# A change to a kernel

A Trainium2 kernel in raw Bass. Each change is traced through the code before it is run; then its result is given, and at the end why.

## The inputs

From the reference program:

~~~python
kernel_name = 'mk_flamingo_gated_d4_seqx_r8_96be85'
~~~

The reference program's inputs, by name, type and shape:

~~~text
x: float32 [4, 256, 256]
ctx_1024: float32 [4, 256, 128]
g_xattn: float32 [4]
g_ffn: float32 [4]
L0_xattn_Wq: float32 [128, 128]
L0_xattn_bq: float32 [128]
L0_xattn_Wk: float32 [128, 128]
L0_xattn_bk: float32 [128]
L0_ffn_gate_w: float32 [64, 256]
L0_ffn_w_gate: float32 [64, 256, 128]
L0_ffn_w_up: float32 [64, 256, 128]
L0_ffn_w_down: float32 [64, 128, 256]
L1_xattn_in_proj_w: float32 [256, 128]
L1_xattn_conv_w: float32 [256, 4]
L1_xattn_conv_b: float32 [256]
L1_xattn_x_proj_w: float32 [40, 256]
L1_xattn_dt_proj_w: float32 [256, 8]
L1_xattn_dt_proj_b: float32 [256]
L1_xattn_A_log: float32 [256, 16]
L1_xattn_D: float32 [256]
L1_ffn_A: float32 [64, 16, 256]
L1_ffn_B: float32 [64, 256, 16]
L1_ffn_W: float32 [256, 256]
L1_ffn_bias: float32 [256]
L2_xattn_Wq: float32 [256, 2048]
L2_xattn_Wk: float32 [128, 2048]
L2_xattn_Wv: float32 [128, 2048]
L2_xattn_Wo: float32 [2048, 256]
L2_xattn_gq: float32 [128]
L2_xattn_gk: float32 [128]
L2_ffn_Wr: float32 [8, 256]
L2_ffn_Wg: float32 [8, 176, 256]
L2_ffn_Wu: float32 [8, 176, 256]
L2_ffn_Wd: float32 [8, 256, 176]
L2_ffn_Wsg: float32 [352, 256]
L2_ffn_Wsu: float32 [352, 256]
L2_ffn_Wsd: float32 [256, 352]
L3_xattn_in_proj_w: float32 [256, 128]
L3_xattn_conv_w: float32 [256, 1, 4]
L3_xattn_conv_b: float32 [256]
L3_xattn_x_proj_w: float32 [40, 256]
L3_xattn_dt_proj_w: float32 [256, 8]
L3_xattn_dt_proj_b: float32 [256]
L3_xattn_A_log: float32 [256, 16]
L3_xattn_D: float32 [256]
L3_ffn_gate_w: float32 [32, 256]
L3_ffn_Wg: float32 [32, 256, 96]
L3_ffn_Wu: float32 [32, 256, 96]
L3_ffn_Wd: float32 [32, 96, 256]
L3_ffn_cWg: float32 [16, 256, 128]
L3_ffn_cWu: float32 [16, 256, 128]
L3_ffn_cWd: float32 [16, 128, 256]
~~~

## The kernel

This version passes the check below. Parts that the changes do not touch are left out, as marked.

~~~python
import math
from contextlib import ExitStack
import concourse.bass as bass
from concourse import mybir
F32 = mybir.dt.float32
BF16 = mybir.dt.bfloat16
I32 = mybir.dt.int32
U32 = mybir.dt.uint32
ALU = mybir.AluOpType
ACT = mybir.ActivationFunctionType
AX_X = mybir.AxisListType.X
ds = bass.ds
P = 128
B, S, D = 4, 256, 256
C = 128
T = B * S
NT = T // P
# ... lines 18 to 42 left out
def flamingo_kernel(nc, A, out):
    with ExitStack() as ctx:
# ... lines 45 to 49 left out
        bank = [ctx.enter_context(nc.psum_tensor(f"bank{i}", [P, HALF], F32)) for i in range(8)]
# ... lines 51 to 100 left out
            sp.dma_start(wqk_rows[:, 0, :], A["L0_xattn_Wq"]).then_inc(s_ld_w0, 16)
            sp.dma_start(wqk_rows[:, 1, :], A["L0_xattn_Wk"]).then_inc(s_ld_w0, 16)
            sp.dma_start(gw_rows[:, :], A["L0_ffn_gate_w"]).then_inc(s_ld_w0, 16)
            sp.dma_start(bqk[:, 0:1], A["L0_xattn_bq"].rearrange("(p a) -> p a", a=1)).then_inc(s_ld_w0, 16)
            sp.dma_start(bqk[:, 1:2], A["L0_xattn_bk"].rearrange("(p a) -> p a", a=1)).then_inc(s_ld_w0, 16)
            sp.dma_start(x[:, :, :], A["x"].rearrange("b (h p) d -> p (b h) d", p=P)).then_inc(s_ld_x, 16)
            sp.dma_start(gates[:, 0, :], A["g_xattn"].rearrange("(a n) -> a n", a=1).to_broadcast([P, LAYERS])).then_inc(s_ld_g, 16)
            sp.dma_start(gates[:, 1, :], A["g_ffn"].rearrange("(a n) -> a n", a=1).to_broadcast([P, LAYERS])).then_inc(s_ld_g, 16)
            ssm_loads_sp(sp)
        def prep_pool(pool):
            link = pool_link
            link(nc.gpsimd.memset(ident[:, :], 0.0))
            nc.gpsimd.affine_select(out=ident[:, :], in_=ident[:, :], compare_op=ALU.not_equal, fill=1.0, base=0,
                                    pattern=[[-1, P]], channel_multiplier=1).then_inc(s_const, 1)
            nc.gpsimd.memset(minus_half[:, :], -0.5).then_inc(s_const, 1)
        def prep_pe(pe, first, last_group):
            if first == 0:
                pe.wait_ge(s_const, 2)
            for n in range(first, last_group):
                blocks, dst = prep_groups[n]
                if n == 0:
                    pe.wait_ge(s_ld_ctx, 16)
                if n == 2:
                    pe.wait_ge(s_ld_w0, 16 * N_W0)
                if n == 3:
                    pe.wait_ge(s_center[0], 1)
                if n == 4:
                    pe.wait_ge(s_center[0], 2)
                    pe.wait_ge(s_ld_ssm, 16 * 18)
                    pe.wait_ge(s_yT, NT // 2)
                if n >= 2:
                    pe.wait_ge(s_prep, n - 1)
                at = 0
                for src in blocks:
                    rows = src.shape[0]
                    last = nc.tensor.transpose(bank[n % 2][0:src.shape[1], at:at + rows], src, ident[0:rows, 0:rows])
                    at += rows
                last.then_inc(s_prep_t, 1)
        def prep_act(act, first, last_group):
            for n in range(first, last_group):
                blocks, dst = prep_groups[n]
                act.wait_ge(s_prep_t, n + 1)
                nc.scalar.copy(dst, bank[n % 2][0:dst.shape[0], 0:dst.shape[1]]).then_inc(s_prep, 1)
        def gate_act(act):
            act.wait_ge(s_ld_g, 32)
            nc.scalar.activation(tanh_g[:, :, :], gates[:, :, :], ACT.Tanh).then_inc(s_gate, 1)
        s_var = sem("s_var")
        s_rstd = sem("s_rstd")
        s_y = sem("s_y")
        s_yT_t = sem("s_yT_t")
        s_yT = sem("s_yT")
        norms = {"n": 0, "t": 0}
        def norm_stats(dve, tiles, updated, count):
            dve.wait_ge(updated, count)
            for i in tiles:
                last = nc.vector.bn_stats(stats[:, i, :], x[:, i, :])
            dve_link(last)
            for j in sorted({i // 2 for i in tiles if i % 2}):
                for i in (2 * j, 2 * j + 1):
                    last = nc.vector.bn_aggr(moments[:, i, :], stats[:, i, :])
# ... lines 161 to 168 stand in the diff
                                            ALU.subtract, ALU.mult).then_inc(s_y, 1)
        def norm_pool(pool, k):
            for j in range(NT // 2):
                pool.wait_ge(s_var, NT // 2 * k + j + 1)
                nc.gpsimd.tensor_tensor(rstd[:, 2 * j:2 * j + 2], var_eps[:, 2 * j:2 * j + 2], minus_half[:, 2 * j:2 * j + 2],
                                        ALU.pow).then_inc(s_rstd, 1)
        def norm_pe(pe, k, t, use=None):
            for j in range(NT // 2):
                pe.wait_ge(s_y, NT * k + 2 * j + 2)
                m = t * NT // 2 + j
                if m >= 2:
                    pe.wait_ge(s_yT, m - 1)
                for h in range(HD):
                    for i in range(2):
                        last = nc.tensor.transpose(bank[m % 2][:, (2 * h + i) * P:(2 * h + i + 1) * P],
                                                   y[:, 2 * j + i, h * P:(h + 1) * P], ident[:, :])
                last.then_inc(s_yT_t, 1)
                if use and j:
                    pe.wait_ge(s_yT, m)
                    use(j - 1)
            if use:
                pe.wait_ge(s_yT, (t + 1) * NT // 2)
                use(NT // 2 - 1)
        def centered_dve(dve, rows):
            n = rows.shape[0]
            dve_link(nc.vector.bn_stats(stats[0:n, 0, :], rows))
            dve_link(nc.vector.bn_aggr(moments[0:n, 0, :], stats[0:n, 0, :]))
            nc.vector.tensor_scalar(rows, rows, moments[0:n, 0, 0:1], None, ALU.subtract).then_inc(s_center[0], 1)
        def rows_turn_pe(pe, b, t, banks):
            m = t * NT // 2 + b
            if m >= 2:
                pe.wait_ge(s_yT, m - 1)
            for h in range(HD):
                for i in range(2):
                    last = nc.tensor.transpose(bank[banks[b % 2]][:, (2 * h + i) * P:(2 * h + i + 1) * P],
                                               x[:, 2 * b + i, h * P:(h + 1) * P], ident[:, :])
            last.then_inc(s_yT_t, 1)
        def rows_turn_act(act, b, t, banks):
            act.wait_ge(s_yT_t, t * NT // 2 + b + 1)
            nc.scalar.copy(yT[:, :, 2 * b * P:(2 * b + 2) * P],
                           bank[banks[b % 2]][:, :].rearrange("p (h n) -> p h n", h=HD)).then_inc(s_yT, 1)
        def pair_logits(to, width, weights):
            def use(j):
                for i in (2 * j, 2 * j + 1):
                    for h in range(HD):
                        use.last = nc.tensor.matmul(to[:, i * width:(i + 1) * width], yT[:, h, i * P:(i + 1) * P],
                                                    weights[:, h, :], start=(h == 0), stop=(h == HD - 1))
            return use
        def norm_act(act, t):
            for j in range(NT // 2):
                m = t * NT // 2 + j
                act.wait_ge(s_yT_t, m + 1)
                nc.scalar.copy(yT[:, :, 2 * j * P:(2 * j + 2) * P],
                               bank[m % 2][:, :].rearrange("p (h n) -> p h n", h=HD)).then_inc(s_yT, 1)
        SSM = ("L1_xattn_", "L3_xattn_")
        DI, DS, DR, DC = 256, 16, 8, 4
        HC = DI // P
        NB = 4
        GB = DS // NB
        GROUPS = B * GB * HC
# ... lines 229 to 389 left out
        def ssm_dt_act(act, m, c, h):
            cols = slice(h * HALF, (h + 1) * HALF)
            lin, s, w = (z[:, c, cols] for z in (ssm_lin, ssm_e, ssm_w))
            if h == 0:
                nc.scalar.activation(ssm_y[:, m, :, c, :], ssm_u[:, c, :].rearrange("p (b l) -> p b l", b=B), ACT.Copy,
                                     scale=ssm_par[:, 2, m, c:c + 1])
            act.wait_ge(s_f0_const, 1)
            act.wait_ge(s_sp_e, 8 * m + 4 + 2 * c + h)
            act_link(nc.scalar.activation(s, lin, ACT.Abs))
            act_link(nc.scalar.activation(s, s, ACT.Sigmoid, scale=-1.0, bias=soft_c[:, 0:1]))
            act_link(nc.scalar.activation(w, s, ACT.Square))
            nc.scalar.activation(ssm_du[:, c, cols], w, ACT.Square, bias=soft_c[:, 1:2])
            nc.scalar.activation(ssm_delta[:, c, cols], w, ACT.Square, scale=math.sqrt(2 * SERIES),
                                 bias=soft_c[:, 2:3]).then_inc(s_sp_e, 1)
# ... lines 404 to 680 left out
        def l0x_dve(dve):
# ... lines 682 to 686 left out
            norm_dve(dve, 0)
# ... lines 688 to 984 left out
        def f0_act_eng(act):
# ... lines 986 to 1026 left out
            for n in range(PAIRS):
# ... lines 1028 to 1030 left out
                if n < 2 * HC:
                    ssm_dt_act(act, 0, n // 2, n % 2)
# ... lines 1033 to 1046 left out
        def f0_dve(dve):
            dve.wait_ge(s_l0_x, B)
            norm_dve(dve, 1)
# ... lines 1050 to 1163 left out
        s_l1_out = sem("s_l1_out")
        s_l1_x = sem("s_l1_x")
# ... lines 1166 to 1182 left out
                for src in blocks:
                    rows = src.shape[0]
                    last = nc.tensor.transpose(bank[banks[n % 2]][0:src.shape[1], at:at + rows], src, ident[0:rows, 0:rows])
                    at += rows
                last.then_inc(written[0], 1)
        def turn_act(act, groups, banks, written, copied):
            for n, (blocks, dst) in enumerate(groups):
                act.wait_ge(written[0], written[1] + n + 1)
                nc.scalar.copy(dst, bank[banks[n % 2]][0:dst.shape[0], 0:dst.shape[1]]).then_inc(copied[0], 1)
        def l1_prep_pe(pe):
            pe.wait_ge(s_l1_ld, 16 * 6)
            turn_pe(pe, l1_groups, (2, 3), (s_l1_pt, 0), (s_l1_prep, 0))
        def l1_prep_act(act):
            for n, (blocks, dst) in enumerate(l1_groups):
                act.wait_ge(s_l1_pt, n + 1)
                scaled = 4 <= n < 8
                nc.scalar.activation(dst, bank[(2, 3)[n % 2]][0:dst.shape[0], 0:dst.shape[1]], ACT.Copy,
                                     scale=1.0 / (K1 * K1) if scaled else 1.0).then_inc(s_l1_prep, 1)
        def l1_pe(pe):
            norm_pe(pe, 3, 2)
            pe.wait_ge(s_yT, 3 * NT // 2)
            pe.wait_ge(s_l1_prep, len(l1_groups))
            pe.wait_ge(s_sp_e, 12)
            pe.wait_ge(s_ones, 1)
            def vectors(i):
                if i >= 2:
                    pe.wait_ge(s_l1_mv, i - 1)
                for q in range(2):
                    for h in range(HD):
                        last = nc.tensor.matmul(bank[2 + 2 * (i % 2) + q][:, :], yT[:, h, i * P:(i + 1) * P],
                                                l1_AT[:, h, q * HALF:(q + 1) * HALF], start=(h == 0), stop=(h == HD - 1))
                last.then_inc(s_l1_vec, 1)
            vectors(0)
            vectors(1)
            for i in range(NT):
                dst = bank[i % 2][:, 0:D]
                if i >= 2:
                    pe.wait_ge(s_l1_x, i - 1)
                for h in range(HD):
                    nc.tensor.matmul(dst, yT[:, h, i * P:(i + 1) * P], l1_WT[:, h, :], start=(h == 0), stop=False)
                pe.wait_ge(s_l1_P, i + 1)
                if i:
                    pe.wait_ge(s_l1_PT, i)
                for c in range(CH):
                    last = nc.tensor.transpose(bank[6 + c // 4][:, (c % 4) * P:(c % 4 + 1) * P],
                                               l1_P[:, i % 2, c * P:(c + 1) * P], ident[:, :])
                last.then_inc(s_l1_Pt, 1)
                if i + 2 < NT:
                    vectors(i + 2)
                pe.wait_ge(s_l1_PT, i + 1)
                for c in range(CH):
                    last = nc.tensor.matmul(dst, l1_PT[:, i % 2, c * P:(c + 1) * P], l1_BT[:, c, :],
                                            start=False, stop=(c == CH - 1))
                last.then_inc(s_l1_out, 1)
        def l1_act(act):
            norm_act(act, 2)
            def squares(i):
                act.wait_ge(s_l1_vec, i + 1)
                if i:
                    act.wait_ge(s_l1_mv, i)
# ... lines 1243 to 1254 stand in the diff
                for q in range(2):
                    last = nc.scalar.copy(l1_PT[:, i % 2, q * HALF:(q + 1) * HALF], bank[6 + q][:, :])
                last.then_inc(s_l1_PT, 1)
        def l1_dve(dve):
            V = nc.vector
            dve.wait_ge(s_z_x, B)
            norm_dve(dve, 3)
            def choose(i):
                dve.wait_ge(s_l1_sq, i + 1)
                dve_link(V.tensor_reduce(l1_arrow[:, :], l1_sq.rearrange("p (a r) -> p a r", r=R1), AX_X, ALU.add))
                dve_link(V.max(l1_top[:, :], l1_arrow[:, :]))
                dve_link(V.memset(l1_top[:, K1:8], -1.0))
                dve_link(V.match_replace(l1_left[:, :], l1_top[:, :], l1_arrow[:, :], -1.0))
                if i >= 2:
                    dve.wait_ge(s_l1_P, i - 1)
                dve_link(V.tensor_tensor(l1_mask[:, i % 2, :], l1_left[:, :], l1_arrow[:, :], ALU.not_equal))
                for q in range(2):
                    half = A1 // 2
                    last = V.tensor_tensor(l1_mv[:, q * HALF:(q + 1) * HALF].rearrange("p (a r) -> p a r", r=R1),
                                           bank[2 + 2 * (i % 2) + q][:, :].rearrange("p (a r) -> p a r", r=R1),
                                           l1_mask[:, i % 2, q * half:(q + 1) * half].unsqueeze(2).to_broadcast([P, half, R1]),
                                           ALU.mult)
                last.then_inc(s_l1_mv, 1)
                dve.wait_ge(s_l1_mv, i + 1)
                V.tensor_reduce(l1_v[:, i % 2, :], l1_mv.rearrange("p (a r) -> p r a", r=R1), AX_X, ALU.add).then_inc(s_l1_v, 1)
            def add(i):
                dve.wait_ge(s_l1_out, i + 1)
                if i == 0:
                    dve.wait_ge(s_ones, 2)
                V.scalar_tensor_tensor(out=x[:, i, :], in0=bank[i % 2][:, 0:D], scalar=tanh_g[:, 1, 1:2], in1=x[:, i, :],
                                       op0=ALU.mult, op1=ALU.add).then_inc(s_l1_x, 1)
                norm_stats(dve, (i,), s_l1_x, i + 1)
            ssm_dt_dve(dve, 1, 0)
            choose(0)
            for i in range(NT):
                if i + 1 < NT:
# ... lines 1291 to 1296 stand in the diff
            pool.wait_ge(s_l1_ld, 16 * 6)
            pool.wait_ge(s_gate, 1)
            pool_link(nc.gpsimd.tensor_tensor(l1_bias[:, :], l1_bias[:, :], tanh_g[:, 1, 1:2].to_broadcast([P, D]), ALU.mult))
            pool.wait_ge(s_y, 4 * NT)
            nc.gpsimd.tensor_tensor(x[:, :, :], x[:, :, :], l1_bias[:, :].unsqueeze(1).to_broadcast([P, NT, D]),
                                    ALU.add).then_inc(s_ones, 1)
            for i in range(NT):
                pool.wait_ge(s_l1_v, i + 1)
                if i >= 2:
                    pool.wait_ge(s_l1_Pt, i - 1)
                if i < 2:
                    pool.wait_ge(s_l1_prep, len(l1_groups))
                nc.gpsimd.tensor_tensor(l1_P[:, i % 2, :].rearrange("p (a r) -> p a r", r=R1),
                                        l1_mask[:, i % 2, :].unsqueeze(2).to_broadcast([P, A1, R1]),
                                        l1_v[:, i % 2, :].unsqueeze(1).to_broadcast([P, A1, R1]),
                                        ALU.mult).then_inc(s_l1_P, 1)
        H, HB = 16, 4
        L2_SCALE_EPS = EPS * P
        at = l1_free + 2 * AR + K1 * A1
        x_wq = area(at, 2, HD * P); at += 2 * HD * P
        x_wk = area(at, 2, P); at += 2 * P
        x_wv = area(at, 2, P); at += 2 * P
        x_wo = area(at, 2, D); at += 2 * D
        x_wvT = area(at, P); at += P
        x_M = area(at, 2, D); at += 2 * D
        x_ctx = area(at, NT, C); at += NT * C
        x_kT = area(at, 2, T); at += 2 * T
        x_qT = area(at, 2, T); at += 2 * T
        x_qsq = area(at, T); at += T
        x_P = area(at, 2, TPB * S); at += 2 * TPB * S
        x_PT = area(at, 2, TPB * S); at += 2 * TPB * S
        x_OT = area(at, 2, S); at += 2 * S
        assert at <= SSM_AT, (at, SSM_AT)
        x_k = area(0, 2 * NT, P)
        x_ksq = area(2 * NT * P, NT, P)
        ssm_acc = area(3 * NT * P, HC, S)
        assert 3 * NT * P + HC * S <= l1_free + 2 * AR + K1 * A1
        x_gqk = sb("x_gqk", [P, 2])
        x_kss = sb("x_kss", [P, NT])
        x_kve = sb("x_kve", [P, NT])
        x_rk = sb("x_rk", [P, NT])
        x_qve = sb("x_qve", [P, NT])
        x_rq = sb("x_rq", [P, 2, NT])
        x_top = sb("x_top", [P, 2, TPB])
        x_nb = sb("x_nb", [P, 2, TPB])
        x_sum = sb("x_sum", [P, B, TPB])
        x_inv = sb("x_inv", [P, B, TPB])
        s_x_g = sem("s_x_g")
        s_x_gqk = sem("s_x_gqk")
        s_x_w = [sem(f"s_x_w{r}") for r in range(2)]
        s_x_wo_ld = sem("s_x_wo_ld")
        s_x_wk = [(s_f0_w[4 + r], 48 * PAIRS // WRING) for r in range(2)]
        s_x_vo = [(s_f0_w[6 + r], 48 * PAIRS // WRING) for r in range(2)]
        (s_x_K, s_x_Kc, s_x_ksq, s_x_kve, s_x_rk, s_x_khat, s_x_kt, s_x_kTc, s_x_q, s_x_qc, s_x_qsq, s_x_ss,
         s_x_qve, s_x_rq, s_x_S, s_x_top, s_x_max, s_x_exp, s_x_inv, s_x_M, s_x_Pt, s_x_PTc, s_x_O, s_x_Oc, s_x_wo,
         s_x_add) = (sem("s_x_" + n) for n in (
             "K Kc ksq kve rk khat kt kTc q qc qsq ss qve rq S top max exp inv M Pt PTc O Oc wo add").split())
        s_x_vT, s_x_vTc, s_x_Mc = (s_l0_energy, B), (s_l0_attT, B), (s_l0_attTp, B)
        s_ssm_half, s_ssm_some = (s_l0_out, B), (s_l0_att, B)
        def after(eng, sem_, value):
# ... lines 1357 to 1403 left out
        def x_pe(pe):
# ... lines 1405 to 1459 left out
                if b == 0:
                    wv_turn(h + 1, r, turns)
                    queries(h + 1, r, 1, turns)
                elif b == 1:
                    square_sums(h + 1)
                    wv_wo(h + 1, r)
                elif b == 2:
                    if not beyond(h + 2):
                        keys(h + 2, k % 2, (0, 1), i * (HB // 2) + (k + 2) // 2)
                else:
                    keys_turn(h + 1, r)
                    if not beyond(h + 2):
                        queries(h + 2, k % 2, 0, i * (HB // 2) + (k + 2) // 2)
            def scores(s, h, r, b):
                if b % 2 == 0:
                    pe.wait_ge(s_x_qc, 2 * h + b // 2 + 1)
                    pe.wait_ge(s_x_kTc, 2 * h + b // 2 + 1)
                after(pe, s_x_exp, s - 1)
                for t in range(TPB):
                    last = nc.tensor.matmul(bank[4 + b % 2][:, t * S:(t + 1) * S],
                                            x_qT[:, r, b * S + t * P:b * S + (t + 1) * P],
                                            x_kT[:, r, b * S:(b + 1) * S], start=True, stop=True)
                last.then_inc(s_x_S, 1)
            def turned(s, b):
                pe.wait_ge(s_x_exp, s + 1)
                after(pe, s_x_PTc, s)
                for j in range(TPB):
                    for i in range(TPB):
                        last = nc.tensor.transpose(bank[6][:, j * S + i * P:j * S + (i + 1) * P],
                                                   x_P[:, b % 2, i * S + j * P:i * S + (j + 1) * P], ident[:, :])
                last.then_inc(s_x_Pt, 1)
            def mixed(s, b):
                if isinstance(s, int) and s == 0:
                    pe.wait_ge(s_x_g, 48)
                pe.wait_ge(s_x_PTc, s + 1)
                after(pe, s_x_Oc, s)
                for j in range(TPB):
                    last = nc.tensor.matmul(bank[7][:, 0:S], x_ctx[:, TPB * b + j, :],
                                            x_PT[:, b % 2, j * S:(j + 1) * S], start=(j == 0), stop=(j == TPB - 1))
                last.then_inc(s_x_O, 1)
            def project_out(s, h, r, b):
                pe.wait_ge(s_x_Oc, s + 1)
                after(pe, s_x_add, s)
                if b == 0:
                    after(pe, s_x_Mc, h + 1)
                for t in range(TPB):
                    last = nc.tensor.matmul(bank[3][:, t * D:(t + 1) * D], x_OT[:, b % 2, t * P:(t + 1) * P],
                                            x_M[:, r, :], start=True, stop=True)
                last.then_inc(s_x_wo, 1)
            def step(i, k, b, ago=2):
                h = i * HB + k
                s = i * (HB * B) + (k * B + b)
                scores(s, h, k % 2, b)
                if ago >= 1:
                    turned(s - 1, (b - 1) % B)
                if ago >= 2:
                    back = b < 2
                    project_out(s - 2, h - back, (k - back) % 2, (b - 2) % B)
                piece(i, k, b)
                if ago >= 1:
# ... lines 1520 to 1525 stand in the diff
            for b in range(B):
                piece(0, -1, b)
            for h in range(H):
                for b in range(B):
                    step(h // HB, h % HB, b, ago=min(h * B + b, 2))
            end = H * B
            turned(end - 1, B - 1)
            project_out(end - 2, H - 1, (H - 1) % 2, B - 2)
            mixed(end - 1, B - 1)
            project_out(end - 1, H - 1, (H - 1) % 2, B - 1)
        def x_act(act):
            def keys_copy(g, r, banks):
                for p in range(2):
                    act.wait_ge(s_x_K, 2 * g + p + 1)
                    after(act, s_x_kt, 2 * g - 2)
                    nc.scalar.copy(x_k[:, NT * r + 4 * p:NT * r + 4 * p + 4, :],
                                   bank[banks[p]][:, :].rearrange("p (t n) -> p t n", t=4)).then_inc(s_x_Kc, 1)
            def keys_squares(g, r, n):
                act.wait_ge(s_x_Kc, 2 * g + n + 1)
                after(act, s_x_kve, g)
                for t in range(4 * n, 4 * n + 4):
                    last = nc.scalar.activation(x_ksq[:, t, :], x_k[:, NT * r + t, :], ACT.Square,
                                                accum_out=x_kss[:, t:t + 1])
                last.then_inc(s_x_ksq, 1)
            def queries_copy(g, r, n):
                act.wait_ge(s_x_q, 2 * g + n + 1)
                after(act, s_x_S, 4 * g - (4 if n else 6))
                nc.scalar.copy(x_qT[:, r, n * HALF:(n + 1) * HALF], bank[2][:, :]).then_inc(s_x_qc, 1)
                act.wait_ge(s_x_qc, 2 * g + n + 1)
                after(act, s_x_ss, g)
                nc.scalar.activation(x_qsq[:, n * HALF:(n + 1) * HALF], x_qT[:, r, n * HALF:(n + 1) * HALF],
                                     ACT.Square).then_inc(s_x_qsq, 1)
            def wv_copy(g):
                after(act, s_x_vT, g + 1)
                after(act, s_x_M, g)
                nc.scalar.copy(x_wvT, bank[0][:, 0:P]).then_inc(s_x_vTc[0], 1)
            def wv_wo_copy(g, r):
                act.wait_ge(s_x_M, g + 1)
                after(act, s_x_wo, 4 * g - 4)
                nc.scalar.activation(x_M[:, r, :], bank[1][:, 0:D], ACT.Copy,
                                     scale=tanh_g[:, 0, 2:3]).then_inc(s_x_Mc[0], 1)
            def keys_turn_copy(g, r):
                if isinstance(g, int) and g == 0:
                    act.wait_ge(s_x_gqk, 1)
                for n in range(2):
                    act.wait_ge(s_x_kt, 2 * g + n + 1)
                    after(act, s_x_S, 4 * g - 4)
                    nc.scalar.activation(x_kT[:, r, n * HALF:(n + 1) * HALF], bank[n][:, :], ACT.Copy,
                                         scale=x_gqk[:, 0:1]).then_inc(s_x_kTc, 1)
            def piece(i, k, b):
                h = i * HB + k
                r = (k + 1) % 2
                if beyond(h + 1):
                    if b < 3:
                        g_turn_act(act, b, (0, 1))
                    return
                if b == 0:
                    wv_copy(h + 1)
                    queries_copy(h + 1, r, 1)
                    if h >= 0 if isinstance(h, int) else True:
                        keys_squares(h + 1, r, 1)
                elif b == 1:
                    wv_wo_copy(h + 1, r)
                elif b == 2:
                    if not beyond(h + 2):
                        keys_copy(h + 2, k % 2, (0, 1))
                else:
                    keys_turn_copy(h + 1, r)
                    if not beyond(h + 2):
                        queries_copy(h + 2, k % 2, 0)
                        keys_squares(h + 2, k % 2, 0)
            def turned_copy(s, b):
                act.wait_ge(s_x_Pt, s + 1)
                after(act, s_x_O, s - 1)
                nc.scalar.copy(x_PT[:, b % 2, :], bank[6][:, :]).then_inc(s_x_PTc, 1)
            def step(i, k, b, first=False):
                s = i * (HB * B) + (k * B + b)
                if not first:
                    turned_copy(s - 1, (b - 1) % B)
                act.wait_ge(s_x_max, s + 1)
                after(act, s_x_Pt, s - 1)
                for t in range(TPB):
                    last = nc.scalar.activation(x_P[:, b % 2, t * S:(t + 1) * S], bank[4 + b % 2][:, t * S:(t + 1) * S], ACT.Exp,
                                                bias=x_nb[:, b % 2, t:t + 1], scale=x_rq[:, k % 2, TPB * b + t:TPB * b + t + 1],
                                                accum_out=x_sum[:, b, t:t + 1])
                last.then_inc(s_x_exp, 1)
                piece(i, k, b)
                if b == 1:
                    ssm_act(act, 1, *x_group(i * HB + k))
            keys_copy(0, 0, (4, 5))
            keys_squares(0, 0, 0)
            keys_squares(0, 0, 1)
            norm_act(act, 3)
            queries_copy(0, 0, 0)
            for b in range(B):
                piece(0, -1, b)
            for h in range(H):
                for b in range(B):
                    step(h // HB, h % HB, b, first=(h == 0 and b == 0))
# ... lines 1625 to 1631 stand in the diff
                dve.wait_ge(s_x_ksq, 2 * g + 2)
                after(dve, s_x_rk, g)
                V.tensor_scalar(x_kve[:, :], x_kss[:, :], 1.0 / P, EPS, ALU.mult, ALU.add).then_inc(s_x_kve, 1)
            def qrms(g):
                dve.wait_ge(s_x_ss, g + 1)
                after(dve, s_x_rq, g)
                V.tensor_scalar(x_qve[:, :], bank[2][:, 0:NT], L2_SCALE_EPS, None, ALU.add).then_inc(s_x_qve, 1)
            def inverse(s, b):
                dve.wait_ge(s_x_exp, s + 1)
                V.reciprocal(x_inv[:, b, :], x_sum[:, b, :]).then_inc(s_x_inv, 1)
            def mixed_copy(s, b):
                dve.wait_ge(s_x_O, s + 1)
                after(dve, s_x_wo, s - 1)
                V.tensor_copy(x_OT[:, b % 2, :], bank[7][:, 0:S]).then_inc(s_x_Oc, 1)
            def add(s, b):
                dve.wait_ge(s_x_wo, s + 1)
                dve.wait_ge(s_x_inv, s + 1)
                after(dve, s_x_add, s)
                for t in range(TPB):
                    row = x[:, TPB * b + t, :]
                    last = V.scalar_tensor_tensor(out=row, in0=bank[3][:, t * D:(t + 1) * D], scalar=x_inv[:, b, t:t + 1], in1=row,
                                                  op0=ALU.mult, op1=ALU.add)
                last.then_inc(s_x_add, 1)
            def step(i, k, b, ago=2):
                h = i * HB + k
                s = i * (HB * B) + (k * B + b)
                par = b % 2
                if b == 0:
                    dve.wait_ge(s_x_rq, h + 1)
                dve.wait_ge(s_x_S, s + 1)
                after(dve, s_x_exp, s - 1)
                V.tensor_reduce(x_top[:, par, :], bank[4 + par][:, :].rearrange("p (t n) -> p t n", t=TPB), AX_X, ALU.max,
                                negate=True).then_inc(s_x_top, 1)
                dve.wait_ge(s_x_top, s + 1)
                for t in range(TPB):
                    last = V.tensor_scalar(x_nb[:, par, t:t + 1], x_top[:, par, t:t + 1],
                                           x_rq[:, k % 2, TPB * b + t:TPB * b + t + 1], None, ALU.mult)
                last.then_inc(s_x_max, 1)
                if ago >= 1:
                    inverse(s - 1, (b - 1) % B)
                if b == 2:
                    ssm_in_product(dve, 1, *x_group(h))
                elif b == 3:
                    ssm_scan(dve, 1, *x_group(h))
                if ago >= 2:
                    add(s - 2, (b - 2) % B)
                if b == 1 and not beyond(h + 1):
                    krms(h + 1)
                if b == 2 and not beyond(h + 1):
                    qrms(h + 1)
                if b == 1 and h and x_group(h)[1] == 0:
                    ssm_out_dve(dve, 1, x_group(h)[0] - 1)
                if ago >= 1:
                    mixed_copy(s - 1, (b - 1) % B)
            krms(0)
            qrms(0)
            ssm_dt_done(dve)
            for h in range(H):
                for b in range(B):
                    step(h // HB, h % HB, b, ago=min(h * B + b, 2))
            end = H * B
            norm_stats(dve, range(0, TPB), s_x_add, end - 3)
            norm_stats(dve, range(TPB, 2 * TPB), s_x_add, end - 2)
            inverse(end - 1, B - 1)
# ... lines 1696 to 1701 stand in the diff
            def krms(g, r):
                pool.wait_ge(s_x_kve, g + 1)
                after(pool, s_x_khat, g)
                nc.gpsimd.tensor_tensor(x_rk[:, :], x_kve[:, :], minus_half[:, :], ALU.pow).then_inc(s_x_rk, 1)
                pool.wait_ge(s_x_rk, g + 1)
                rows = x_k[:, NT * r:NT * (r + 1), :]
                nc.gpsimd.tensor_tensor(rows, rows, x_rk[:, :].unsqueeze(2).to_broadcast([P, NT, P]),
                                        ALU.mult).then_inc(s_x_khat, 1)
            def qrms(g, r):
                pool.wait_ge(s_x_qve, g + 1)
                after(pool, s_x_exp, 4 * g - 4)
                nc.gpsimd.tensor_tensor(x_rq[:, r, :], x_qve[:, :], minus_half[:, :], ALU.pow).then_inc(s_x_rq, 1)
            def head(i, k, final=False):
                h = i * HB + k
                if not final:
                    krms(h + 1, (k + 1) % 2)
                    qrms(h + 1, (k + 1) % 2)
                ssm_out_pool(pool, 1, *x_group(h))
            krms(0, 0)
            qrms(0, 0)
            for h in range(H):
                head(h // HB, h % HB, final=(h == H - 1))
        E2, F2, FS2, K2 = 8, 176, 352, 2
        RC = E2 * F2 // P
        g_rows = [P] * RC + [min(P, FS2 - i * P) for i in range(-(-FS2 // P))]
        GC = len(g_rows)
        g_T = area(0, 3, 3 * D)
        g_raw = area(l1_free, 3, 3 * D)
        at = l1_free + 3 * 3 * D
        g_wbc = area(at, 3, T); at += 3 * T
        g_sg = area(at, 2, HALF); at += 2 * HALF
        g_m = area(at, HALF); at += HALF
        g_hT = area(at, 4, HALF); at += 4 * HALF
        assert 3 * 3 * D <= 3 * NT * P and at <= SSM_AT
        g_p = sb("g_p", [P, NT, E2])
        g_top = sb("g_top", [P, NT])
        g_sum = sb("g_sum", [P, NT])
        g_best = sb("g_best", [P, NT, 8])
        g_idx = sb("g_idx", [P, NT, 8], U32)
        g_idxf = sb("g_idxf", [P, NT, 8])
        g_eq = sb("g_eq", [P, NT, 2, E2])
        g_w = sb("g_w", [P, NT, E2])
        g_wT = ssm_y[0:E2, 0, :, :, :].rearrange(
            "p b c l -> p (b c l)")[:, 0:T]
        w_rows = nc.dram_tensor("w_rows", [E2, T], F32, kind="Internal").ap()
        def wait(eng, signal, value):
            eng.wait_ge(signal[0], signal[1] + value)
        s_g_pt = (s_l1_pt, len(l1_groups))
        s_g_prep = (s_l1_prep, len(l1_groups))
        s_g_logit = (s_l1_vec, NT)
        s_g_exp = (s_l1_mv, NT)
        s_g_top = (s_l1_sq, NT)
        s_g_w = (s_l1_v, NT)
        s_g_wt = (s_l1_Pt, NT)
        s_g_wT = (s_l1_PT, NT)
        s_g_rows = (s_x_g, 48)
        s_g_gu = (s_l1_P, NT)
        s_g_sg = (s_x_ksq, 2 * H)
        s_g_h = (s_x_Kc, 2 * H)
        s_g_d = (s_l1_out, NT)
        s_g_x = (s_l1_x, NT)
# ... lines 1763 to 1867 left out
                n, k = g_steps[t]
                rows = g_rows[g_order[k]]
                wait(pe, s_g_prep, max(k + 1, *(j + 1 for j in range(GC) if j < SH or g_turn_at(j) <= t - 2)))
                if t >= 2:
                    wait(pe, s_g_h, t - 1)
                for w in range(2):
                    for h in range(HD):
                        at = (2 * w + h) * rows
                        last = nc.tensor.matmul(bank[2 * (t % 2) + w][0:rows, :], g_T[:, k % 3, at:at + rows],
                                                yT[:, h, n * HALF:(n + 1) * HALF], start=(h == 0), stop=(h == HD - 1))
                last.then_inc(s_g_gu[0], 1)
            def down(t):
                n, k = g_steps[t]
                rows = g_rows[g_order[k]]
                wait(pe, s_g_h, t + 1)
                for i in range(NT // 2):
                    last = nc.tensor.matmul(bank[4 + 2 * n + i // 2][:, i % 2 * D:(i % 2 + 1) * D],
                                            g_hT[0:rows, t % 4, i * P:(i + 1) * P], g_T[0:rows, k % 3, 2 * D:3 * D],
                                            start=(k == 0 and i % 2 == 0), stop=(k == GC - 1),
                                            skip_group_check=True)
                last.then_inc(s_g_d[0], 1)
            gate_up(0)
            for t in range(STEPS):
                if t + 1 < STEPS:
                    gate_up(t + 1)
                for k in range(SH, GC):
                    if g_turn_at(k) == t:
                        wait(pe, s_g_h, t + 1)
                        g_turn_pe(pe, k, (2 * (t % 2), 2 * (t % 2) + 1))
                if t == SH:
                    wait(pe, s_g_wT, 2)
                down(t)
                if t == SH - 1:
                    wait(pe, s_g_w, 1)
                    for q in range(2):
                        for i in range(4):
                            last = nc.tensor.transpose(bank[6 + q][0:E2, i * P:(i + 1) * P], g_w[:, 4 * q + i, :], ident[:, :])
                    last.then_inc(s_g_wt[0], 1)
        def g_act(act):
            norm_act(act, 4)
            wait(act, s_g_top, 1)
            nc.scalar.activation(g_p[:, :, :], g_p[:, :, :], ACT.Exp).then_inc(s_g_exp[0], 1)
            for t in range(STEPS):
                rows = g_rows[g_order[g_steps[t][1]]]
                wait(act, s_g_gu, t + 1)
                if t >= 2:
                    wait(act, s_g_h, t - 1)
                nc.scalar.activation(g_sg[0:rows, t % 2, :], bank[2 * (t % 2)][0:rows, :], ACT.Silu).then_inc(s_g_sg[0], 1)
                for k in range(SH, GC):
                    if g_turn_at(k) == t - 1:
                        g_turn_act(act, k, (2 * ((t - 1) % 2), 2 * ((t - 1) % 2) + 1))
                if t == SH:
                    wait(act, s_g_wt, 1)
                    for q in range(2):
                        nc.scalar.copy(g_wT[:, q * HALF:(q + 1) * HALF], bank[6 + q][0:E2, :]).then_inc(s_g_wT[0], 1)
                for what, q in (g_work[t + 1] if t + 1 < STEPS else []):
                    if what == "product":
                        ssm_act(act, 1, *g_group(q))
        def g_pool(pool):
            for q in range(XG, GROUPS):
                ssm_out_pool(pool, 1, *g_group(q))
# ... lines 1929 to 1935 stand in the diff
            V.tensor_tensor(g_p[:, :, :], logits, g_top[:, :].unsqueeze(2).to_broadcast([P, NT, E2]),
                            ALU.subtract).then_inc(s_g_top[0], 1)
            ssm_out_dve(dve, 1, g_group(XG)[0] - 1)
            wait(dve, s_g_exp, 1)
            dve_link(V.tensor_reduce(g_sum[:, :], g_p[:, :, :], AX_X, ALU.add))
            dve_link(V.reciprocal(g_sum[:, :], g_sum[:, :]))
            dve_link(V.tensor_tensor(g_p[:, :, :], g_p[:, :, :], g_sum[:, :].unsqueeze(2).to_broadcast([P, NT, E2]), ALU.mult))
            for i in range(NT):
                last = V.max(g_best[:, i, :], g_p[:, i, :])
            dve_link(last)
            for i in range(NT):
                last = V.max_index(g_idx[:, i, :], g_best[:, i, :], g_p[:, i, :])
            dve_link(last)
            dve_link(V.tensor_copy(g_idxf[:, :, :], g_idx[:, :, :]))
            for i in range(NT):
                last = V.tensor_tensor(g_eq[:, i, :, :], iota_e[:, 0:E2].unsqueeze(1).to_broadcast([P, K2, E2]),
                                       g_idxf[:, i, 0:K2].unsqueeze(2).to_broadcast([P, K2, E2]), ALU.is_equal)
            dve_link(last)
            dve_link(V.tensor_tensor(g_w[:, :, :], g_eq[:, :, 0, :], g_eq[:, :, 1, :], ALU.add))
            V.tensor_tensor(g_w[:, :, :], g_w[:, :, :], g_p[:, :, :], ALU.mult).then_inc(s_g_w[0], 1)
            def add(n):
                wait(dve, s_g_d, STEPS - 1 + n)
                for i in range(2):
                    rows = x[:, 4 * n + 2 * i:4 * n + 2 * i + 2, :].rearrange("p a n -> p (a n)")
                    V.scalar_tensor_tensor(out=rows, in0=bank[4 + 2 * n + i][:, :], scalar=tanh_g[:, 1, 2:3], in1=rows,
                                           op0=ALU.mult, op1=ALU.add).then_inc(s_g_x[0], 1)
                norm_stats(dve, range(4 * n, 4 * n + 4), s_g_x[0], s_g_x[1] + 2 * n + 2)
            for t in range(STEPS):
                n, k = g_steps[t]
                rows = g_rows[g_order[k]]
                wait(dve, s_g_sg, t + 1)
                if t >= 4:
                    wait(dve, s_g_d, t - 3)
                if t:
                    wait(dve, s_g_h, t)
                h = g_hT[0:rows, t % 4, :]
                if k < SH:
                    V.tensor_tensor(h, g_sg[0:rows, t % 2, :], bank[2 * (t % 2) + 1][0:rows, :], ALU.mult).then_inc(s_g_h[0], 1)
                else:
                    m = k - SH
                    if n == 0:
                        wait(dve, s_g_bc[m % 3], 16 * g_bc_count(m))
                    dve_link(V.tensor_tensor(g_m, g_sg[:, t % 2, :], bank[2 * (t % 2) + 1][:, :], ALU.mult))
                    V.tensor_tensor(h, g_m, g_wbc[:, m % 3, n * HALF:(n + 1) * HALF], ALU.mult).then_inc(s_g_h[0], 1)
                for what, q in g_work[t]:
                    if what == "product":
                        ssm_in_product(dve, 1, *g_group(q))
                    else:
                        ssm_scan(dve, 1, *g_group(q))
                    b, j = g_group(q)
                    if what == "scan" and j == HC - 1 and b > g_group(XG)[0]:
                        ssm_out_dve(dve, 1, b - 1)
                if t == g_last + 2:
                    ssm_out_dve(dve, 1, B - 1)
            add(0)
            add(1)
        E3, F3, K3, GROUP3 = 32, 96, 4, 2
        E3S, F3S, SMALL = E3 // GROUP3, 128, 0.05
        FULL = T * K3 // P
        TILES = FULL + E3
# ... lines 1996 to 2288 left out
        def e_dve(dve):
            V = nc.vector
            dve.wait_ge(s_z_x, 2 * B)
            norm_dve(dve, 7)
# ... lines 2293 to 2432 left out
        def _(act):
# ... lines 2434 to 2444 left out
            for h in range(2):
                ssm_dt_act(act, 1, 0, h)
# ... lines 2447 to 2495 left out
~~~

## The check

Each version is built for the chip and then run in the instruction-level simulator with its race detector on. The run must end, and the outputs must be finite and agree with the reference within bounds. A version can fail by a data race, a semaphore race, a deadlock, NaN or inf, wrong values, a read of memory that it has not written, or a refusal by the build. The simulator fills memory that was never written with NaN and refuses most reads of bytes that still belong to an earlier tile.

## Change 1, to the kernel above

~~~diff
--- before.py
+++ after.py
@@ -161,8 +161,8 @@
                 dve_link(last)
                 nc.vector.tensor_scalar(var_eps[:, 2 * j:2 * j + 2], moments[:, 2 * j:2 * j + 2, 1], EPS, None,
                                         ALU.add).then_inc(s_var, 1)
-        def norm_dve(dve, k):
-            for j in range(NT // 2):
+        def norm_dve(dve, k, pairs=range(NT // 2)):
+            for j in pairs:
                 dve.wait_ge(s_rstd, NT // 2 * k + j + 1)
                 for i in (2 * j, 2 * j + 1):
                     nc.vector.tensor_scalar(y[:, i, :], x[:, i, :], moments[:, i, 0:1], rstd[:, i:i + 1],
@@ -1243,12 +1243,13 @@
                 for q in range(2):
                     last = nc.scalar.activation(l1_sq[:, q * HALF:(q + 1) * HALF], bank[2 + 2 * (i % 2) + q][:, :], ACT.Square)
                 last.then_inc(s_l1_sq, 1)
-            for h in range(2):
-                ssm_dt_act(act, 1, 1, h)
             squares(0)
+            ssm_dt_act(act, 1, 1, 0)
             for i in range(NT):
                 if i + 1 < NT:
                     squares(i + 1)
+                if i == 0:
+                    ssm_dt_act(act, 1, 1, 1)
                 act.wait_ge(s_l1_Pt, i + 1)
                 if i >= 2:
                     act.wait_ge(s_l1_out, i - 1)
@@ -1291,6 +1292,8 @@
                     choose(i + 1)
                 if i == 0:
                     ssm_dt_dve(dve, 1, 1)
+                if i == NT - 1:
+                    norm_dve(dve, 4, range(B - 1))
                 add(i)
         def l1_pool(pool):
             nc.gpsimd.memset(ones_col[:, :], 1.0).then_inc(s_ones, 1)
@@ -1520,6 +1523,7 @@
                     mixed(s - 1, (b - 1) % B)
             pe.wait_ge(s_l1_mv, NT)
             keys(0, 0, (4, 5), 0)
+            pe.wait_ge(s_l1_x, NT)
             norm_pe(pe, 4, 3)
             pe.wait_ge(s_yT, 4 * NT // 2)
             queries(0, 0, 0, 0)
@@ -1625,7 +1629,7 @@
             turned_copy(H * B - 1, B - 1)
         def x_dve(dve):
             V = nc.vector
-            norm_dve(dve, 4)
+            norm_dve(dve, 4, (B - 1,))
             dve.wait_ge(s_x_g, 48)
             V.tensor_tensor(x_gqk[:, 0:1], x_gqk[:, 0:1], x_gqk[:, 1:2], ALU.mult).then_inc(s_x_gqk, 1)
             def krms(g):
@@ -1696,6 +1700,7 @@
             add(end - 2, B - 2)
             norm_stats(dve, range(2 * TPB, 3 * TPB), s_x_add, end - 1)
             mixed_copy(end - 1, B - 1)
+            norm_dve(dve, 5, range(B - 2))
             add(end - 1, B - 1)
             norm_stats(dve, range(3 * TPB, 4 * TPB), s_x_add, end)
         def x_pool(pool):
@@ -1929,7 +1934,7 @@
         def g_dve(dve):
             V = nc.vector
             dve.wait_ge(s_x_add, H * B)
-            norm_dve(dve, 5)
+            norm_dve(dve, 5, range(B - 2, B))
             wait(dve, s_g_logit, 1)
             logits = bank[6][:, 0:NT * E2].rearrange("p (i e) -> p i e", i=NT)
             dve_link(V.tensor_reduce(g_top[:, :], logits, AX_X, ALU.max))
~~~

### Trace

1. Hunks, in order.
- `norm_dve` gains `pairs`. The default is still four pairs, and its body touches `y`, `x`, `moments`, `rstd`, `s_rstd` and `s_y`.
- `l1_act`: `squares(0)` moves before `ssm_dt_act(act, 1, 1, 0)`, and `ssm_dt_act(act, 1, 1, 1)` moves after `squares(1)`. They touch `l1_sq`, banks 2 to 5, `ssm_*` and `s_sp_e`.
- `l1_dve`: at i = 7, `norm_dve(dve, 4, range(3))` runs before `add(7)`.
- `x_pe`: adds `pe.wait_ge(s_l1_x, NT)` before `norm_pe(pe, 4, 3)`.
- `x_dve` start: norm 4 covers pair 3 only.
- `x_dve` end: norm 5 pairs 0 and 1 run before `add(end - 1)`.
- `g_dve`: norm 5 pairs 2 and 3.

2. Are all pairs covered once, in order? NT = 8 and B = 4. Norm 4 runs pairs 0, 1, 2 and then 3. Norm 5 runs 0, 1 and then 2, 3. Each pair adds 2 to `s_y`: norm 4 takes it from 32 to 38 and then 40, norm 5 from 40 to 44 and then 48. `norm_pe` waits for `NT * k + 2 * j + 2`, which is 34, 36, 38, 40 for k = 4. The increments stay on one engine in the same sequence, so each count still stands for the same pairs.

3. ACT reorder: can the `s_sp_e` counts go wrong? `ssm_dt_act(1, 1, 0)` waits for 8 + 4 + 2 = 14 and `(1, 1, 1)` for 15. The main block issues `ssm_dt_act(act, 1, 0, h)`, which waits for 12 and 13 and leaves 14. The moved calls make 15 and 16. `l1_pe` waits only for 12, so `vectors(0)` does not need them. The order among the calls is unchanged.

4. Can the reorder form a cycle? `squares(0)` needs `s_l1_vec` 1. The PE's earlier waits in `l1_pe` are those of `norm_pe(pe, 3, 2)`, `s_yT` 12, `s_l1_prep`, `s_sp_e` 12 and `s_ones` 1, none of them from the moved calls. `squares(1)` needs `s_l1_vec` 2 and `s_l1_mv` 1. The second comes from `choose(0)`, which needs `s_l1_sq` 1 and follows `ssm_dt_dve(dve, 1, 0)`. If that one needs only c = 0 results, they are already made. DVE then runs `choose(1)`, whose `s_l1_sq` 2 precedes the second moved call, and then `ssm_dt_dve(dve, 1, 1)`, which can wait for 16. ACT reaches 16 before its `s_l1_Pt` wait. The body of `ssm_dt_dve` is left out, but its argument c places the need, and the c = 1 call stands after `choose(1)`. No cycle is visible.

5. Do the moved activations touch anything that `squares` writes? They use `ssm_lin`, `ssm_e`, `ssm_w`, `ssm_du`, `ssm_delta`, `ssm_y` and `ssm_u`. The printed asserts keep later areas below `SSM_AT`; the placements of `ssm_e`, `ssm_w` and `l1_sq` are left out. DVE consumed c = 1 after `choose(1)` before the change too, so `ssm_du` and `ssm_delta` already coexisted with `l1_sq`. For the temporaries, overlap stays unseen.

6. Early norm 4: is `rstd` ready before `add(7)`? The wait values are 17, 18 and 19. Norm statistics for pair j come from `norm_stats` in `add(2j + 1)`: add(1), add(3) and add(5) bring `s_var` to 17, 18 and 19. All precede i = 7, and pair 3 is not needed.

7. Can Pool reach `norm_pool` for k = 4? Its last `l1_pool` trip needs `s_l1_v` 8 and `s_l1_Pt` 6. `choose(7)` is issued at i = 6, ahead of the added call. The PE's trip 5 transposes need `s_l1_P` 6 and `s_l1_PT` 5, and none of this needs add(7). PE trip 7 needs `s_l1_x` 6, given by add(5), and its transposes need `s_l1_P` 8. Pool then gives `s_rstd` 17 to 19. The place of the call to `norm_pool` is left out. `norm_pool` itself waits pair by pair, so pairs 0 to 2 come out without pair 3.

8. Data of early norm 4. It reads `x` tiles 0 to 5 and `moments` 0 to 5. `add(7)` writes tile 7, `bn_stats` writes `stats` 7, and `bn_aggr` writes `moments` 6 and 7. These are disjoint. The inputs are older: `norm_stats` waits for `s_l1_x`, and the `moments` pass through `dve_link`, `s_var` and `s_rstd`. Is `y` free? Its readers are the transposes of `norm_pe(pe, 3, 2)`. PE waits for `s_yT` 12 after them, and DVE has waited for `s_l1_out` 7 in add(6). The reads are finished and ordered.

9. PE may now see `s_y` 34 while DVE still reads L1 outputs. Norm t = 3 has m = 12 to 15 and writes `bank[m % 2]`, banks 0 and 1. `add(6)` reads bank 0 and `add(7)` bank 1. Formerly `s_y` 34 followed both adds; now it precedes add(7). The Trainium skill's PSUM page says a TensorE write and a VectorE read in one bank and quadrant collide even at different addresses. The added `pe.wait_ge(s_l1_x, NT)` waits for 8, which only add(7) produces by its own completion. Banks 0 and 1 are closed.

10. Does that wait deadlock? add(7) needs `s_l1_out` 8, from PE's `l1_pe`, earlier on its queue. The early norm needs Pool only. `keys(0, 0, (4, 5), 0)` stands ahead of the wait, as before, under `s_l1_mv` 8. Could later increments meet it? `s_g_x` adds to the same semaphore only in `g_dve`, long after PE has passed. It closes.

11. Early norm 5. It waits for `s_rstd` 21 and 22. `norm_stats(dve, range(0, TPB), s_x_add, end - 3)` and the next one give `s_var` 21 and 22 beforehand. They follow s_x_add 61 and 62, which finish tiles 0 to 3. `add(63)` changes tiles 6 and 7. The norm reads only 0 to 3, so values match.

12. Can Pool be stuck behind add(63)? Its last item in `x_pool` is `ssm_out_pool` for group 15. The DVE scan for that group was issued at step b = 3 of head 15, and its product at b = 2. ACT's `ssm_act` ran at b = 1. The body of `ssm_out_pool` is left out; nothing printed ties it to `s_x_add` 64. `norm_pool` for k = 5 comes afterwards at an unprinted place. `mixed_copy(63)` precedes the norm, so PE's `project_out(63)` is not held back either.

13. Does earlier `s_y` 42 expose a bank with no wait like that of step 9? Norm t = 4 has m = 16 onward, banks 0 and 1 again. Their last readers are ACT copies in `g_turn_act` for head 15, b < 3. PE's own `mixed(end - 1)` waits for `s_x_PTc` 64, produced by ACT's final `turned_copy`, behind every such copy on ACT's FIFO queue. PE passes it before leaving `x_pe`. DVE's outstanding add(63) reads bank 3, which norm 5 does not write. Logits go to bank 6, whose last ACT read is that same copy. `down` writes banks 4 to 7 only after `s_g_h`, which DVE makes after add(63).

14. `y` and `yT` for norm 5: the readers of `y` in `norm_pe(pe, 4, 3)` finished before `queries(0, 0, 0, 0)`, and the DVE waits of the head loop depend on them. `yT` is overwritten only after a PE transpose signals `s_yT_t`, and PE completes matmuls in program order, so the last `queries` reads are done. `rstd` pair 0 is rewritten by Pool after `s_var` 21, which follows the norm 4 reads. The DVE write of `var_eps` follows the waits on `s_rstd` 17 to 20.

15. Weighing. The riskiest new overlap is PE's transpose into bank 1 beside the DVE read in add(7), closed by `pe.wait_ge(s_l1_x, NT)`. The norm 5 counterpart closes through `s_x_PTc` 64. What stays open is the unprinted position of `norm_pool` and the unprinted placement of the SSM temporaries. No printed line gives a fault, so the forecast is that the version runs and agrees with the reference.

Verdict before the run: it passes the check (chance of passing: 86 in 100).

### Result

The version passed the check. It also gave the right result on a Trainium2 chip.

## Why change 1 passed

A near version failed with a data race:

~~~text
PsumBankConflict: PSUM bank conflict (core 0): PE WRITE(bank1) and the earlier DVE READ(bank1) both use PSUM bank 1, partitions 0-31, and nothing orders them: the earlier instruction is DVE instruction #513 and engine PE is only synchronized with DVE instructions through #510.
[cut]
~~~

From that version to this one:

~~~diff
--- before.py
+++ after.py
@@ -1524,4 +1524,5 @@
             pe.wait_ge(s_l1_mv, NT)
             keys(0, 0, (4, 5), 0)
+            pe.wait_ge(s_l1_x, NT)
             norm_pe(pe, 4, 3)
             pe.wait_ge(s_yT, 4 * NT // 2)
~~~

The easiest place to break is the L1 to L2 handover. `if i == NT - 1: norm_dve(dve, 4, range(B - 1))` raises `s_y` to 34, 36 and 38 before `add(7)`. `norm_pe(pe, 4, 3)` waits for 34 and then transposes into `bank[m % 2]` with m = 12 to 15, so banks 0 and 1. `add(7)` still reads `bank[i % 2]`, bank 1. Before the change all of norm 4 was issued after every add; now `s_y` no longer speaks for the last one.

The added `pe.wait_ge(s_l1_x, NT)` asks for 8, and the eighth increment is `add(7)`'s own completion. The near version differs only by lacking that line. Its message names PE WRITE(bank1) after DVE READ(bank1), with PE synchronized only through DVE #510 while the read is #513. Those are likely the second norm transpose (m = 13) and `add(7)`.

The rule is in the message and in the Trainium skill's PSUM page: accesses of two engines to one bank and quadrant must be ordered, whichever addresses they touch. The wait adds no cycle: `add(7)` needs `s_l1_out` 8, which PE issues earlier, and the early norm needs only Pool results for pairs 0 to 2.

The trace in hindsight. The forecast was right. Step 9 decided it: it found bank 1 shared by the transposes and `add(7)`, and closed it with the added wait; step 10 showed that the wait can be met. Recounted: `s_rstd` 17 to 19 for the early pairs of norm 4, 21 and 22 for norm 5, `s_sp_e` waits 14 and 15, m = 12 to 15. Steps 4, 5, 7 and 12 rested partly on left-out lines: the body of `ssm_dt_dve`, the placement of the SSM temporaries, the position of `norm_pool`, and `ssm_out_pool`. The pass settles those doubts for this schedule in the simulator, and the chip run gave the right result.

To carry over. When normalization of early tiles is moved ahead of the last PSUM read, check whether the semaphore that lets PE go on still implies that read's completion; if not, PE needs a wait that does imply it, such as one on the reader's own increment, before it rewrites the bank.
